# A change to a kernel

A Trainium2 kernel in raw Bass. Each change is traced through the code before it is run; then its result is given, and at the end why.

## The inputs

The reference program's inputs, by name, type and shape:

~~~text
L0_attn_x: float32 [4, 2048, 512]
L0_attn_mu_r: float32 [512]
L0_attn_mu_k: float32 [512]
L0_attn_mu_v: float32 [512]
L0_attn_wkv_w: float32 [512]
L0_attn_wkv_u: float32 [512]
L0_attn_Wr: float32 [512, 512]
L0_attn_Wk: float32 [512, 512]
L0_attn_Wv: float32 [512, 512]
L0_attn_Wo: float32 [512, 512]
L0_ffn_W1: float32 [2048, 512]
L0_ffn_W2: float32 [512, 2048]
L0_ffn_W3: float32 [2048, 512]
~~~

## The kernel

This version passes the check below. Parts that the changes do not touch are left out, as marked.

~~~python
from contextlib import ExitStack
import concourse.bass as bass
import numpy as np
from concourse import mybir
B, T, C, H = 4, 2048, 512, 2048
P = 128
N = 512
PAIRS = B * T // (2 * N)
PAIRS_PER_ROW = T // (2 * N)
KT = C // P
TT = N // P
FT = H // P
EPS = 1e-5
START = -1e38
R_UNITS = 6 * KT
MIX_AHEAD = 3
W2_LOADS = 4
# ... lines 18 to 54 left out
SPLIT_AT = {u: n for n, u in enumerate(SPLITS)}
RAWS = first_raws()
RAW_AT = {u: n for n, u in enumerate(RAWS)}
# ... lines 58 to 60 left out
RAW_TURN = [RAW_SLOT[:m].count(slot) for m, slot in enumerate(RAW_SLOT)]
# ... lines 62 to 67 left out
SLOTS = 3
HIDB = 4
# ... lines 70 to 81 stand in the diff
    ALU, ACT = mybir.AluOpType, mybir.ActivationFunctionType
    def dram(name, shape):
# ... lines 84 to 90 left out
    turned = dram("turned", [FT, P, C])
    ctx = ExitStack()
    with ctx:
        def sb(name, shape, dt=f32, stack=ctx):
            return stack.enter_context(nc.sbuf_tensor(name, shape, dt))
        def sem(name):
            return ctx.enter_context(nc.semaphore(name))
        gamma = [ctx.enter_context(nc.psum_tensor(f"gamma{i}", [P, N], f32)) for i in range(3)]
        alpha = ctx.enter_context(nc.psum_tensor("alpha", [P, N], f32))
        acc = [ctx.enter_context(nc.psum_tensor(f"acc{i}", [P, C], f32)) for i in range(TT)]
# ... lines 101 to 110 left out
        with ExitStack() as early:
            fly = [sb(f"fly{i}", [P, FT, C], f32, early) for i in range(2)]
# ... lines 113 to 117 left out
        kvr = [None, sb("kvr1", [P, 3, KT, N])]
# ... lines 119 to 121 left out
        with ExitStack() as early:
            had = sb("had", [P, 2, P], f32, early)
# ... lines 124 to 143 left out
        half = sb("half", [P, TT])
        carry = sb("carry", [P, KT, 3])
        carry_kept = sb("carry_kept", [P, 3])
        stats = sb("stats", [P, 2 * TT, 6])
        mean_var = sb("mean_var", [P, 2 * TT, 2])
        var_eps = sb("var_eps", [P, TT])
        mean_rstd = sb("mean_rstd", [P, 2, 2, TT])
        mixf = [step_buf[i][:, 0, :] for i in range(MIX_AHEAD)]
        mix = [mix_buf[i][:, 1:3, :] for i in range(MIX_AHEAD)]
# ... lines 153 to 155 left out
        def counted(name, n):
            s = sem(name)
            per[s.name] = n
            return s
        vec_loaded, had_loaded = sem("vec_loaded"), sem("had_loaded")
        x0_loaded = [sem(f"x0_loaded{i}") for i in range(4)]
        xt0_loaded = [sem(f"xt0_loaded{i}") for i in range(2)]
        raw_loaded = [sem(f"raw_loaded{i}") for i in range(RAW)]
        w2_loaded = [sem(f"w2_loaded{i}") for i in range(W2_LOADS)]
        turned_loaded = [sem(f"turned_loaded{i}") for i in range(W2_LOADS)]
        half_stored, turned_stored = sem("half_stored"), sem("turned_stored")
        w_stored = [sem(f"w_stored{i}") for i in range(3)]
        last_stored = sem("last_stored")
        v_stored = [sem(f"v_stored{i}") for i in range(2)]
        w_loaded = [sem(f"w_loaded{i}") for i in range(3)]
        last_loaded = sem("last_loaded")
        v_loaded = [sem(f"v_loaded{i}") for i in range(2)]
        hidb_loaded = [sem(f"hidb_loaded{i}") for i in range(HIDB)]
# ... lines 174 to 177 left out
        tok_stored = counted("tok_stored", 32)
# ... lines 179 to 181 left out
        w2_psum = sem("w2_psum")
        r_done = counted("r_done", R_UNITS)
        r_bank_done = counted("r_bank_done", 18)
        u_done = counted("u_done", 7 * FT)
        da_done, db_done = counted("da_done", ND), counted("db_done", ND)
        acc_a_tile, acc_b_tile = counted("acc_a_tile", TT - 1), counted("acc_b_tile", TT - 1)
        w2_copied = sem("w2_copied")
        split_hi = sem("split_hi")
        decay_made = sem("decay_made")
        mix_prev, mix_hi = counted("mix_prev", R_UNITS), counted("mix_hi", R_UNITS)
        kvr_ready = counted("kvr_ready", R_UNITS)
# ... lines 193 to 197 left out
        split_lo = sem("split_lo")
        sum_made = sem("sum_made")
        rstd_ready = counted("rstd_ready", 2)
        const_made = sem("const_made")
        pro_step = sem("pro_step")
# ... lines 203 to 212 left out
        stats_made, mean_var_made = counted("stats_made", 8), counted("mean_var_made", 8)
# ... lines 214 to 216 left out
        def wait(eng, s, t, k):
            value = t * per[s.name] + k
            if not isinstance(value, int) or value > 0:
                eng.wait_ge(s, value)
# ... lines 221 to 266 left out
        def _(sp):
# ... lines 268 to 279 left out
            def load_r(r, n):
                if isinstance(r, int) and r <= 1:
                    s, k = stored_in(("r", 9 + n % 3))
                    sp.wait_ge(s, k)
                if n < 3:
                    if isinstance(r, int) and r == 1:
                        s, k = stored_in(("u", FT - 1, n))
                        sp.wait_ge(s, k)
                    wait(sp, u_done, r - 1, 7 * (FT - 1) + 2 * n + 2)
                else:
                    wait(sp, r_done, r, n - 2)
                sp.dma_start(wring[n % 3][:, :, :].bitcast(f32), r_from(n)).then_inc(w_loaded[n % 3], 16)
            def load_u(s, j, i):
# ... lines 293 to 304 left out
                else:
                    wait(sp, r_done, s, R_UNITS - 2 + i)
# ... lines 307 to 350 left out
            def load_rows(r, q):
                if q:
                    wait(sp, stats_made, r, 2 * q)
                else:
                    wait(sp, stats_made, r - 1, 8)
# ... lines 356 to 361 left out
            def store_tokens(r, h):
                wait(sp, rstd_ready, r, h + 1)
                sp.dma_start(token_rows[h].rearrange("a (q p t) -> p a q t", q=2, t=2),
                             mean_rstd[:, h, :, :].rearrange("p a (q t) -> p a q t", t=2)).then_inc(tok_stored, 16)
# ... lines 366 to 373 stand in the diff
                    sp.wait_ge(split_lo, max(freed_by(RAWS[m]) for m in range(len(RAWS)) if RAW_SLOT[m] >= 4) + 1)
                if h:
# ... lines 376 to 379 left out
            def store_out(s, h):
                wait(sp, out_ready, s, TT * (h + 1))
                sp.dma_start(rows(out, s, h), res[:, :, :]).then_inc(out_stored, 16)
            def first_half(s, j):
# ... lines 384 to 387 left out
                if not is_last(s):
# ... lines 389 to 392 left out
                    if j in (6, 10):
                        store_tokens(s + 1, (j - 6) // 4)
# ... lines 395 to 426 left out
            def down_step(s, n):
# ... lines 428 to 448 left out
                if not is_last(s):
                    if n + 3 < R_UNITS:
                        load_r(s + 1, n + 3)
                    else:
                        load_u(s + 1, 0, n + 3 - R_UNITS)
# ... lines 454 to 459 left out
            def load_raw(m):
                name = RAWS[m]
                if name[0] == "r":
                    source = w_units["kvr"[name[1] // KT]][name[1] % KT]
                elif name[0] == "d":
                    kind, i = DOWN_A[name[1]]
                    source = turned[i] if kind == "w2" else w_units["wo"][i]
                    if kind == "w2":
                        sp.wait_ge(turned_stored, 16 * W2_LOADS)
                else:
                    source = w_units[name[0]][name[1]]
                if held_before(m) is not None:
                    sp.wait_ge(split_lo, freed_by(held_before(m)) + 1)
                slot = RAW_SLOT[m]
                sp.dma_start(raw[slot][:, :], source).then_inc(raw_loaded[slot], 16)
            raws = [0]
            def store_split(unit):
                n = SPLIT_AT[unit]
                sp.wait_ge(split_lo, n + 1)
                to = r_from(unit[1]) if unit[0] == "r" else d_from(DOWN_A[unit[1]]) if unit[0] == "d" \
                    else u_from(unit[1], unit[2])
                sp.dma_start(to, split_place(unit).bitcast(f32)).then_inc(stored_in(unit)[0], 16)
                reach = RAW_AT["d", 1] if unit[0] == "r" else len(RAWS)
                while raws[0] < reach and freed_by(held_before(raws[0])) <= n:
                    load_raw(raws[0])
                    raws[0] += 1
            def first_up_step(j):
                for i in down_splits(j):
                    store_split(("d", i))
                first_half(0, j)
                store_split(("u", j, 3))
                if j:
                    store_hidden_b(0, j - 1)
                for i in range(3):
                    if j + 1 < FT:
                        store_split(("u", j + 1, i))
                    else:
                        next_units(0, j, i)
            def load_w2(i):
                tiles = slice(i * FT // W2_LOADS, (i + 1) * FT // W2_LOADS)
                sp.dma_start(fly[0][:, tiles, :],
                             w_units["w2"][tiles].rearrange("j p c -> p j c")).then_inc(w2_loaded[i], 16)
            def store_half_turned(i):
                tiles = FT // W2_LOADS
                sp.wait_ge(w2_copied, tiles * (i + 1))
                sp.dma_start(half_turned[i * tiles * P:(i + 1) * tiles * P, :].rearrange("(j p) c -> p j c", p=P),
                             fly[1][:, i * tiles:(i + 1) * tiles, :]).then_inc(half_stored, 16)
            def load_half_turned(i):
                if i == 0:
                    sp.wait_ge(w2_psum, FT)
                    sp.wait_ge(half_stored, 16 * W2_LOADS)
                tiles = slice(i * FT // W2_LOADS, (i + 1) * FT // W2_LOADS)
                sp.dma_start(fly[0][:, tiles, :], half_turned.rearrange("(q l) c -> q l c", l=FT)[:, tiles, :])\
                    .then_inc(turned_loaded[i], 16)
            def store_turned(i):
                tiles = slice(i * FT // W2_LOADS, (i + 1) * FT // W2_LOADS)
                sp.wait_ge(w2_copied, FT + tiles.stop)
                sp.dma_start(turned[tiles].rearrange("j p c -> p j c"), fly[1][:, tiles, :]).then_inc(turned_stored, 16)
            def load_rows_first(q):
                sp.dma_start(x0[:, 2 * q:2 * q + 2, :], x[q * 2 * P:(q + 1) * 2 * P, :]
                             .rearrange("(p t) c -> p t c", t=2)).then_inc(x0_loaded[q], 16)
            def load_columns_first(h):
                sp.dma_start(xt[:, :, 1 + h * N:1 + (h + 1) * N],
# ... lines 523 to 562 stand in the diff
                for j in range(FT):
                    if is_first(s):
                        first_up_step(j)
                    else:
                        up_step(s, j)
                if is_first(s):
                    for i in down_splits(FT):
                        store_split(("d", i))
                    load_u(1, 0, 3)
                for n in range(R_UNITS):
                    down_step(s, n)
            over_pairs(sp, pair)
            for tt in range(TT):
                wait(sp, out_ready, PAIRS - 1, TT + tt + 1)
                sp.dma_start(out[((2 * PAIRS - 1) * TT + tt) * P:((2 * PAIRS - 1) * TT + tt + 1) * P, :],
                             res[:, tt, :]).then_inc(out_stored, 16)
            wait(sp, out_stored, PAIRS - 1, 16 + 16 * TT)
        @block.gpsimd
        def _(pool):
            def inverse_root(r, h):
                wait(pool, var_ready, r, h + 1)
                wait(pool, tok_stored, r - 1, 16 * (h + 1))
                pool.tensor_tensor(mean_rstd[:, h, 1, :], var_eps[:, :], half[:, :], ALU.pow).then_inc(rstd_ready, 1)
            def lo(unit):
                pool.wait_ge(split_hi, SPLIT_AT[unit] + 1)
                to = split_place(unit)
                pool.tensor_tensor(to[:, 1, :], split_source(unit), to[:, 0, :].bitcast(f32), ALU.subtract)\
                    .then_inc(split_lo, 1)
            def make_sums(j):
# ... lines 592 to 595 left out
                if j == 0:
                    pool.wait_ge(w2_psum, 2 * FT)
# ... lines 598 to 602 left out
                pool.tensor_tensor(sums[:, 0, :], sums[:, 1, :], w1[:, near], ALU.subtract).then_inc(sum_made, 1)
                pool.wait_ge(sum_made, 4 * j + 3)
# ... lines 605 to 615 stand in the diff
            for j in range(FT):
                for i in down_splits(j):
                    lo(("d", i))
                lo(("u", j, 3))
                if j + 1 < FT:
                    make_sums(j + 1)
                    for i in range(3):
                        lo(("u", j + 1, i))
                if j in (5, 9):
                    inverse_root(1, (j - 5) // 4)
            for i in down_splits(FT):
                lo(("d", i))
            with pool.Fori(2, PAIRS) as r:
                inverse_root(r, 0)
                inverse_root(r, 1)
        @block.tensor
        def _(pe):
            def wait_split(unit):
                pe.wait_ge(split_lo, SPLIT_AT[unit] + 1)
            def up_weights(s, j, i):
                if is_first(s):
                    wait_split(("u", j, i))
                elif i == 3:
# ... lines 639 to 667 left out
            def product(s, j, piece):
# ... lines 669 to 672 left out
                if piece == 1:
                    if j == 0:
                        wait(pe, xs_hi, s, 7)
                        wait(pe, xs_lo, s, 7)
                        wait(pe, kvr_ready, s, R_UNITS - 3)
                    elif j == 1:
                        wait(pe, kvr_ready, s, R_UNITS)
                    else:
                        wait(pe, gate_b_sum, s, j - 1)
                elif piece == 2:
                    if j == 0:
                        wait(pe, kvr_ready, s, R_UNITS - 2)
                    else:
                        wait(pe, gate_a_sum, s, j)
                elif piece == 5:
                    if j == 0:
                        wait(pe, kvr_ready, s, R_UNITS - 1)
# ... lines 690 to 708 left out
            def down_a(s, i, tiles):
# ... lines 710 to 713 left out
                for tt in tiles:
                    if i == 0:
                        wait(pe, out_ready, s - 1, TT + tt + 1)
# ... lines 717 to 733 left out
            def up_step(s, j):
# ... lines 735 to 750 left out
                if j in EXTRA_AT:
                    down_a(s, EXTRA_AT[j], range(TT))
            def r_unit(r, n):
                g, kt = divmod(n, KT)
                w = r_weights(r, n)
                m_in = mix[n % MIX_AHEAD]
                wait(pe, mix_hi, r, n + 1)
                wait(pe, mix_lo, r, n + 1)
                for m in range(KT):
                    if kt == 0 and g:
                        wait(pe, kvr_ready, r, KT * (g - 1) + m + 1)
                    elif kt == 0:
                        if m == 0:
                            wait(pe, ha_full, r - 1, FT)
                        elif m == 1:
# ... lines 766 to 773 left out
                    if m == KT - 1:
                        last.then_inc(r_done, 1)
                    elif kt == KT - 1:
                        last.then_inc(r_bank_done, 1)
            def turn_across_tiles():
                for j in range(FT):
                    pe.wait_ge(turned_loaded[j * W2_LOADS // FT], 16)
# ... lines 781 to 797 stand in the diff
                down_a(s, ND - 2, range(TT))
                if not is_last(s):
                    r_unit(s + 1, 0)
                down_a(s, ND - 1, range(TT))
                if not is_last(s):
                    for n in range(1, 4):
                        r_unit(s + 1, n)
                for i in range(ND):
                    down_b(s, i)
                    if not is_last(s):
                        r_unit(s + 1, 4 + i)
            pe.wait_ge(w2_copied, 2 * FT)
            over_pairs(pe, pair)
        @block.scalar
        def _(act):
            def mix_first(r, n):
                g, kt = divmod(n, KT)
                h, q = divmod(g, 3)
                if n == 0:
                    wait(act, shift_ready, r, 1)
                if q == 0 and kt % 2 == 0:
                    wait(act, xt_ready, r, 2 * h + kt // 2 + 1)
                if n >= MIX_AHEAD:
                    wait(act, mix_lo, r, n + 1 - MIX_AHEAD)
                elif n < 2:
                    wait(act, gate_a, r - 1, FT - 1 + n)
                else:
                    wait(act, lin_b_sum, r - 1, FT)
                act.activation(mixf[n % MIX_AHEAD], xt[:, kt, h * N:(h + 1) * N], ACT.Copy,
                               scale=one_less_mu[:, q, kt:kt + 1]).then_inc(mix_prev, 1)
            def mix_second(r, n):
                wait(act, mix_full, r, n + 1)
                if n >= MIX_AHEAD:
                    wait(act, r_done, r, n + 1 - MIX_AHEAD)
                elif n < 2:
                    wait(act, gate_b, r - 1, FT - 1 + n)
                else:
                    wait(act, hb_full, r - 1, FT)
                act.activation(mix[n % MIX_AHEAD][:, 0, :], mixf[n % MIX_AHEAD], ACT.Copy).then_inc(mix_hi, 1)
            def evacuate(r, g):
                h, q = divmod(g, 3)
                for m in range(KT):
                    if m < KT - 1:
                        wait(act, r_bank_done, r, 3 * g + m + 1)
                    else:
                        wait(act, r_done, r, KT * (g + 1))
                    if q == 0 and m == 0:
                        wait(act, att_full, r - 1, KT * (h + 1))
                    act.activation(kvr[h][:, q, m, :], r_bank[m][:, :], ACT.Tanh if q == 2 else ACT.Copy,
                                   scale=0.5 if q == 2 else 1.0).then_inc(kvr_ready, 1)
            def copy_sum(s, j, piece, to):
                wait(act, u_done, s, 7 * j + PIECES.index(piece) + 1)
                bank = gamma[(j + 2) % 3] if piece == 5 else gamma[j % 3]
                act.activation(to, bank[:, :], ACT.Copy).then_inc(u_copied, 1)
            def gate_b_tanh(s, j):
                wait(act, gate_b_sum, s, j + 1)
                wait(act, fb_stored, s, 16 * j)
                act.activation(fb, u_two[j % 2], ACT.Tanh, scale=0.5).then_inc(tanh_b, 1)
            def gate_a_tanh(s, j):
                wait(act, gate_a_sum, s, j + 1)
                if j >= 2:
                    wait(act, ha_lo, s, DOWN_A.index(("w2", j - 2)) + 1)
                act.activation(fa[j % 2], p_one[j % 2], ACT.Tanh, scale=0.5).then_inc(tanh_a, 1)
            def hidden_a_hi(s, i):
# ... lines 862 to 870 left out
                act.activation(hid[i % SLOTS][:, 0, :], fa[c % 2] if kind == "w2" else attf[:, :],
                               ACT.Copy).then_inc(ha_hi, 1)
            def hidden_b_hi(s, i):
# ... lines 874 to 878 left out
                act.activation(hid[(i + ND) % SLOTS][:, 0, :], hidb[i % HIDB][:, :], ACT.Copy).then_inc(hb_hi, 1)
            def rectified(r, w):
                wait(act, exp_arg, r, 2 * w + 2)
                act.activation(e_one[:, :, :], z[:, :, :], ACT.Relu).then_inc(wkv_exp, 1)
                act.activation(e_two[:, :, :], z[:, :, :], ACT.Relu, scale=-1.0).then_inc(wkv_exp, 1)
            def exponentials(r, w):
                for i, of in enumerate((e_one, e_two)):
                    wait(act, wkv_exp, r, 4 * w + i + 1)
                    act.activation(of[:, :, :], of[:, :, :], ACT.Exp, scale=-1.0).then_inc(wkv_exp, 1)
# ... lines 888 to 894 stand in the diff
                        wait(act, xt_ready, r, 4)
                    wait(act, u_done, r - 1, 7 * FT)
                    kt, h = {0: (0, 0), 1: (2, 0), 5: (2, 1)}[i]
                    of = xt[:, kt:kt + 2, 1 + h * N:1 + (h + 1) * N]
                else:
                    wait(act, xs_made, r, {3: 1, 2: 2, 4: 3, 6: 4}[i])
                    of = right_f[:, i, :, :]
                act.activation(to, of, ACT.Copy).then_inc(xs_hi, 1)
            def split_high(unit):
                before = previous_in_place(unit)
                if unit[0] != "u" or unit[2] in (0, 3):
                    wait_raw(act, unit if unit[0] != "u" else ("w1" if unit[2] == 0 else "w3", unit[1]))
                else:
                    act.wait_ge(sum_made, 4 * (unit[1] + 1))
                if before is not None:
                    act.wait_ge(*stored_in(before))
                if unit[0] == "r" and before is not None:
                    wait(act, r_done, 0, unit[1] - 2)
                if unit[0] == "u":
                    if unit[1]:
                        wait(act, u_done, 0, 7 * (unit[1] - 1) + min(2 * unit[2] + 2, 7))
                    elif unit[2] < 3:
                        wait(act, r_done, 0, R_UNITS - 2 + unit[2])
                if unit[0] == "d" and before is not None:
                    wait(act, da_done, 0, unit[1] - 1)
                act.activation(split_place(unit)[:, 0, :], split_source(unit), ACT.Copy).then_inc(split_hi, 1)
            def up_step(s, j):
# ... lines 922 to 925 left out
                if j == 0 or j == 1:
                    if j == 0:
                        wait(act, r_done, s, R_UNITS)
# ... lines 929 to 963 left out
            def turn(s):
# ... lines 965 to 967 left out
                if is_first(s):
                    for i in down_splits(FT):
                        split_high(("d", i))
                gate_b_tanh(s, FT - 1)
                if not last:
                    mix_second(s + 1, 0)
                hidden_a_hi(s, ND - 1)
                if not last:
                    mix_first(s + 1, 1)
                    mix_first(s + 1, 2)
                    mix_second(s + 1, 1)
                    mix_second(s + 1, 2)
                    mix_first(s + 1, 3)
            def down_step(s, n):
                with_r, with_d = not is_last(s), not (isinstance(s, int) and s < 0)
                r = s + 1
                if with_r:
                    if n % KT == KT - 1:
                        evacuate(r, n // KT)
                    if n + MIX_AHEAD < R_UNITS:
                        mix_second(r, n + MIX_AHEAD)
                    if n + MIX_AHEAD + 1 < R_UNITS:
                        mix_first(r, n + MIX_AHEAD + 1)
                if with_d:
                    if 1 <= n < 1 + ND:
                        hidden_b_hi(s, n - 1)
                    if n == WKV_LAST_AT + 1:
                        rectified(s, 7)
# ... lines 996 to 1008 stand in the diff
            act.activation(decay[:, :], exp_w[:, :], ACT.Copy, scale=-1.0).then_inc(decay_made, 1)
# ... lines 1010 to 1034 stand in the diff
                        act.activation(fly[1][:, i, :], acc[i % TT][:, :], ACT.Copy).then_inc(w2_copied, 1)
                if n + 3 >= R_UNITS:
                    split_high(("u", 0, n + 3 - R_UNITS))
            def pair(s):
                for j in range(FT):
                    up_step(s, j)
                turn(s)
                for n in range(R_UNITS):
                    down_step(s, n)
            over_pairs(act, pair)
        @block.vector
        def _(dve):
            def wide(a):
                return a.broadcast_to([P, 2, N])
            def token_stats(r, h, q):
                first = isinstance(r, int) and r == 0
                if first:
                    dve.wait_ge(x0_loaded[2 * h + q], 16)
                else:
                    wait(dve, x_loaded, r - 1, 16 * (2 * h + q + 1))
                for t in range(2):
                    dve.bn_stats(stats[:, 4 * h + 2 * q + t, :],
                                 x0[:, 4 * h + 2 * q + t, :] if first else xrow[:, t, :]).then_inc(stats_made, 1)
            def token_mean_var(h, q):
                for t in range(2):
                    i = 4 * h + 2 * q + t
                    dve.bn_aggr(mean_var[:, i, :], stats[:, i, :]).then_inc(mean_var_made, 1)
            def add_eps(r, h):
                tiles = slice(TT * h, TT * h + TT)
                wait(dve, mean_var_made, r, TT * h + TT)
                wait(dve, tok_stored, r - 1, 16 * (h + 1))
                dve.tensor_copy(mean_rstd[:, h, 0, :], mean_var[:, tiles, 0]).then_inc(mean_copied, 1)
                wait(dve, mean_copied, r, h + 1)
                if h:
                    wait(dve, rstd_ready, r, h)
                dve.tensor_scalar(var_eps[:, :], mean_var[:, tiles, 1], EPS, None, ALU.add).then_inc(var_ready, 1)
            def columns(h, pair):
                return xt[:, 2 * pair:2 * pair + 2, 1 + h * N:1 + (h + 1) * N]
            def centre(r, h, pair):
                if pair == 0:
                    if isinstance(r, int) and r == 0:
                        dve.wait_ge(xt0_loaded[h], 16)
                    else:
                        wait(dve, xt_loaded, r - 1, 64)
                    wait(dve, tok_loaded, r, 16 * (h + 1))
                a = columns(h, pair)
# ... lines 1081 to 1087 stand in the diff
            def shift(r):
                dve.tensor_scalar(xt[:, :, 0:1], xt[:, :, 2 * N:2 * N + 1],
                                  keep[:, bass.ds(r, 1)], None, ALU.mult).then_inc(shift_ready, 1)
            def mix_item(r, n):
                g, kt = divmod(n, KT)
                h, q = divmod(g, 3)
                f = mixf[n % MIX_AHEAD]
                wait(dve, mix_prev, r, n + 1)
                dve.scalar_tensor_tensor(f, xt[:, kt, 1 + h * N:1 + (h + 1) * N], vec[:, q, kt:kt + 1], f,
                                         ALU.mult, ALU.add).then_inc(mix_full, 1)
            def mix_rest(r, n):
                f, m = mixf[n % MIX_AHEAD], mix[n % MIX_AHEAD]
                wait(dve, mix_hi, r, n + 1)
                if n == 2:
                    wait(dve, fb_stored, r - 1, 16 * FT)
                dve.tensor_tensor(m[:, 1, :], f, m[:, 0, :].bitcast(f32), ALU.subtract).then_inc(mix_lo, 1)
            def right_made(r, i):
                ak, bk = (xt[:, 0:2, 1 + h * N:1 + (h + 1) * N] for h in range(2))
                ak_far, bk_far = (xt[:, 2:4, 1 + h * N:1 + (h + 1) * N] for h in range(2))
                t_one, t_two, t_three, t_four = (right_f[:, k, :, :] for k in (3, 2, 4, 6))
                if i == 0:
                    wait(dve, u_done, r - 1, 7 * FT)
                    if isinstance(r, int) and r == 0:
                        dve.wait_ge(turned_stored, 16 * W2_LOADS)
                    wait(dve, xt_ready, r, 4)
                if i == 0:
                    dve.tensor_tensor(t_one, bk, ak, ALU.subtract).then_inc(xs_made, 1)
                elif i == 1:
                    wait(dve, xs_made, r, 1)
                    dve.tensor_tensor(t_two, bk_far, t_one, ALU.subtract).then_inc(xs_made, 1)
                elif i == 2:
# ... lines 1119 to 1122 left out
            def right_lo(r, k):
                i = RIGHT_ORDER[k]
                wait(dve, xs_hi, r, k + 1)
                if k < 3:
                    kt, h = {0: (0, 0), 1: (2, 0), 5: (2, 1)}[i]
                    of = xt[:, kt:kt + 2, 1 + h * N:1 + (h + 1) * N]
                else:
                    wait(dve, xs_made, r, 4)
                    of = right_f[:, i, :, :]
                dve.tensor_tensor(xs_low[:, i, :, :], of, xs_high[:, i, :, :].bitcast(f32), ALU.subtract)\
                    .then_inc(xs_lo, 1)
            def wkv(r, w_item, stage):
# ... lines 1135 to 1227 left out
            def recurrence(s, j, slot):
                w_item, stage = divmod(3 * j + slot, 8)
                wkv(s, 1 + w_item, stage)
            def normalisation(r, j):
                if j == 0:
                    wait(dve, mix_full, r - 1, R_UNITS)
# ... lines 1234 to 1243 left out
            def up_step(s, j):
# ... lines 1245 to 1260 left out
                if j in (2, 4, 6, 8) and not is_last(s):
                    wait(dve, stats_made, s + 1, j)
                gate_a_applied(s, j)
                if j in (2, 4, 6, 8) and not is_last(s):
                    token_mean_var((j - 2) // 4, (j - 2) // 2 % 2)
            def turn(s):
                last = is_last(s)
                if not last:
                    mix_item(s + 1, 0)
                hidden_a(s, FT - 1)
                gate_b_applied(s, FT - 1)
                if not last:
                    mix_rest(s + 1, 0)
                hidden_b(s, FT - 1)
                hidden_a_lo(s, ND - 1)
                if not last:
                    mix_item(s + 1, 1)
                    mix_item(s + 1, 2)
                    mix_rest(s + 1, 1)
                    mix_rest(s + 1, 2)
                    mix_item(s + 1, 3)
            def add_residual(s, h, tiles):
                for tt in tiles:
                    if tt < TT - 1:
# ... lines 1285 to 1288 left out
                        wait(dve, res_loaded, s, 16 * (h + 1))
                    dve.tensor_tensor(res[:, tt, :], res[:, tt, :], acc[tt][:, :], ALU.add).then_inc(out_ready, 1)
# ... lines 1291 to 1296 stand in the diff
                    if n + MIX_AHEAD < R_UNITS:
                        mix_rest(r, n + MIX_AHEAD)
                if with_d:
                    if 1 <= n < 1 + ND:
                        hidden_b_lo(s, n - 1)
# ... lines 1302 to 1321 stand in the diff
            dve.wait_ge(pro_step, 4)
            dve.memset(keep[:, 0:PAIRS + 1:PAIRS_PER_ROW], 0.0).then_inc(pro_step, 1)
# ... lines 1324 to 1328 left out
            for q in range(2):
                token_stats(0, 0, q)
                dve.wait_ge(stats_made, 2 * q + 2)
                token_mean_var(0, q)
            add_eps(0, 0)
# ... lines 1334 to 1355 stand in the diff
                for j in range(FT):
                    up_step(s, j)
                turn(s)
                for n in range(R_UNITS):
                    down_step(s, n)
                add_residual(s, 1, range(TT))
            over_pairs(dve, pair)
HIDB_TURNS = [len(range(i, ND, HIDB)) for i in range(HIDB)]
def _square_units(w):
    return np.ascontiguousarray(w.T).reshape(KT, P, C)
def _up_units(w):
    return np.ascontiguousarray(w.reshape(P, FT, KT, P).transpose(1, 3, 2, 0)).reshape(FT, P, KT * P)
def kernel(L0_attn_x, L0_attn_mu_r, L0_attn_mu_k, L0_attn_mu_v, L0_attn_wkv_w, L0_attn_wkv_u,
# ... lines 1369 to 1371 left out
    weights = {
        "k": _square_units(np.asarray(L0_attn_Wk)), "v": _square_units(np.asarray(L0_attn_Wv)),
        "r": _square_units(np.asarray(L0_attn_Wr)), "wo": _square_units(np.asarray(L0_attn_Wo)),
        "w1": _up_units(np.asarray(L0_ffn_W1)), "w3": _up_units(np.asarray(L0_ffn_W3)),
        "w2": np.ascontiguousarray(np.asarray(L0_ffn_W2).T).reshape(FT, P, C),
    }
    vectors = np.stack([np.asarray(v).reshape(KT, P).T for v in
                        (L0_attn_mu_k, L0_attn_mu_v, L0_attn_mu_r, L0_attn_wkv_w, L0_attn_wkv_u)], axis=1)
    hadamard = [np.ones((1, 1), np.float32)]
# ... lines 1381 to 1389 left out
        "hadamard": np.ascontiguousarray(np.stack([hadamard[-1], across_tiles], axis=1), np.float32),
# ... lines 1391 to 1398 left out
~~~

## The check

Each version is built for the chip and then run in the instruction-level simulator with its race detector on. The run must end, and the outputs must be finite and agree with the reference within bounds. A version can fail by a data race, a semaphore race, a deadlock, NaN or inf, wrong values, a read of memory that it has not written, or a refusal by the build. The simulator fills memory that was never written with NaN and refuses most reads of bytes that still belong to an earlier tile.

## Change 1, to the kernel above

~~~diff
--- before.py
+++ after.py
@@ -70,12 +70,14 @@
 ADD_A_AT = {1: (0, 1), 2: (2, 3)}
 CENTRE_AT, SCALE_AT = {3: 0, 5: 1}, {4: 0, 6: 1}
 WKV_LAST_AT, WKV_FIRST_AT = 3, 11
-MADE_AT = {8: 0, 10: 1, 12: 2, 14: 3}
-HIGH_AT = {8: 0, 9: 1, 10: 2, 11: 3, 13: 4, 15: 5, 17: 6}
-LOW_AT = {9: 0, 11: 1, 13: 2, 16: 3, 19: 4, 20: 5, 21: 6}
-FIRST_MADE_AT = {n: n - 13 for n in range(13, 17)}
-FIRST_HIGH_AT = {n: n - 13 for n in range(13, 20)}
-FIRST_LOW_AT = {n: n - 17 for n in range(17, 24)}
+MADE_AT = {8: (0,), 10: (1,), 12: (2,), 14: (3,)}
+HIGH_AT = {8: (0,), 9: (1,), 10: (2,), 11: (3,), 13: (4,), 15: (5,), 17: (6,)}
+LOW_AT = {9: (0,), 11: (1,), 13: (2,), 16: (3,), 19: (4,), 20: (5,), 21: (6,)}
+PASS_ONE_AFTER, PASS_TWO_AFTER = 8, 14
+FIRST_CENTRE_AT, FIRST_SCALE_AT = {4: 0, 6: 1}, {5: 0, 7: 1}
+FIRST_MADE_AT = {16: (0, 1), 17: (2,), 18: (3,)}
+FIRST_HIGH_AT = {15: (0,), 16: (1,), 17: (2, 3), 18: (4,), 19: (5,), 20: (6,)}
+FIRST_LOW_AT = {18: (0,), 19: (1,), 20: (2,), 21: (3,), 22: (4, 5), 23: (6,)}
 LAST_RING = 5
 def build(nc, x, x_t, w_units, vectors, hadamard, out):
     f32, f32r = mybir.dt.float32, mybir.dt.float32r
@@ -366,8 +368,8 @@
             def load_tokens(r, h):
                 if h:
                     wait(sp, xt_ready, r, 2)
-                else:
-                    wait(sp, tok_stored, r, 16)
+                if h == 0 or isinstance(r, int) and r == 0:
+                    wait(sp, tok_stored, r, 16 * (h + 1))
                 sp.dma_start(tok[:, :, :], token_rows[h].partition_broadcast(P)).then_inc(tok_loaded, 16)
             def load_residual(s, h):
                 if is_first(s) and h == 0:
@@ -523,40 +525,48 @@
                              x_t[0:P, :].rearrange("p (k n) -> p k n", k=KT)[:, :, h * N:(h + 1) * N])\
                     .then_inc(xt0_loaded[h], 16)
             def first_down_step(n):
-                if n < 12:
+                if n < PASS_ONE_AFTER:
                     store_split(("r", n))
                 if n == 1:
+                    load_w2(0)
+                if n == 2:
+                    load_columns_first(1)
+                if n == 3:
+                    load_w2(1)
+                    store_tokens(0, 1)
+                if n == 4:
                     load_tokens(0, 1)
-                if n < W2_LOADS:
-                    store_half_turned(n)
-                if W2_LOADS < n <= 2 * W2_LOADS:
-                    load_half_turned(n - W2_LOADS - 1)
-                if n == 11:
+                    load_w2(2)
+                if n == 5:
+                    load_w2(3)
+                if n == PASS_ONE_AFTER:
+                    for i in range(PASS_ONE_AFTER, 12):
+                        store_split(("r", i))
+                    for i in range(W2_LOADS):
+                        store_half_turned(i)
+                if 12 <= n + 3 < R_UNITS:
+                    load_r(0, n + 3)
+                if 0 <= n - PASS_ONE_AFTER - 1 < W2_LOADS:
+                    load_half_turned(n - PASS_ONE_AFTER - 1)
+                if n == PASS_TWO_AFTER:
                     for i in range(W2_LOADS):
                         store_turned(i)
-                if 12 <= n + 3 < R_UNITS:
-                    load_r(0, n + 3)
                 if n + 3 >= R_UNITS:
                     store_split(("u", 0, n + 3 - R_UNITS))
             load_rows_first(0)
             load_rows_first(1)
             sp.dma_start(vec[:, :, :], vectors).then_inc(vec_loaded, 16)
             load_columns_first(0)
-            sp.dma_start(had[:, :, :], hadamard).then_inc(had_loaded, 16)
             for m in range(2):
                 load_raw(m)
-            load_rows_first(2)
-            load_rows_first(3)
+            sp.dma_start(had[:, :, :], hadamard).then_inc(had_loaded, 16)
             store_tokens(0, 0)
-            load_w2(0)
             load_tokens(0, 0)
             for m in range(2, RAW):
                 load_raw(m)
             raws[0] = RAW
-            for i in range(1, W2_LOADS):
-                load_w2(i)
-            load_columns_first(1)
-            store_tokens(0, 1)
+            load_rows_first(2)
+            load_rows_first(3)
             for n in range(R_UNITS):
                 first_down_step(n)
             def pair(s):
@@ -605,11 +615,10 @@
                 pool.tensor_tensor(sums[:, 3, :], w1[:, far], sums[:, 0, :], ALU.subtract).then_inc(sum_made, 1)
             pool.wait_ge(const_made, 1)
             inverse_root(0, 0)
-            lo(("r", 0))
-            lo(("r", 1))
-            inverse_root(0, 1)
-            for n in range(2, 12):
+            for n in range(12):
                 lo(("r", n))
+                if n == 3:
+                    inverse_root(0, 1)
             make_sums(0)
             for i in range(3):
                 lo(("u", 0, i))
@@ -781,17 +790,20 @@
                     pe.wait_ge(w2_copied, FT + j + 1 - TT)
                     pe.matmul(acc[j % TT][:, :], had[:, 1, :], fly[0][:, j, :], start=True, stop=True)\
                         .then_inc(w2_psum, 1)
-            pe.wait_ge(had_loaded, 16)
-            for j in range(FT):
-                pe.wait_ge(w2_loaded[j * W2_LOADS // FT], 16)
-                if j >= TT:
-                    pe.wait_ge(w2_copied, j + 1 - TT)
-                pe.matmul(acc[j % TT][:, :], had[:, 0, :], fly[0][:, j, :], start=True, stop=True).then_inc(w2_psum, 1)
-            for n in range(12):
+            def turn_within_tiles():
+                pe.wait_ge(had_loaded, 16)
+                for j in range(FT):
+                    pe.wait_ge(w2_loaded[j * W2_LOADS // FT], 16)
+                    if j >= TT:
+                        pe.wait_ge(w2_copied, j + 1 - TT)
+                    pe.matmul(acc[j % TT][:, :], had[:, 0, :], fly[0][:, j, :], start=True, stop=True)\
+                        .then_inc(w2_psum, 1)
+            for n in range(R_UNITS):
                 r_unit(0, n)
-            turn_across_tiles()
-            for n in range(12, R_UNITS):
-                r_unit(0, n)
+                if n == PASS_ONE_AFTER:
+                    turn_within_tiles()
+                if n == PASS_TWO_AFTER:
+                    turn_across_tiles()
             def pair(s):
                 for j in range(FT):
                     up_step(s, j)
@@ -888,7 +900,7 @@
             def right_hi(r, k):
                 i = RIGHT_ORDER[k]
                 if isinstance(r, int) and r == 0:
-                    act.wait_ge(turned_stored, 16 * W2_LOADS)
+                    act.wait_ge(w2_psum, 2 * FT)
                 to = xs_high[:, i, :, :]
                 if k < 3:
                     if k == 0:
@@ -996,13 +1008,13 @@
                     if n == WKV_LAST_AT + 2:
                         exponentials(s, 7)
                 if with_r:
-                    if n == WKV_FIRST_AT + 1:
+                    if with_d and n == WKV_FIRST_AT + 1:
                         rectified(r, 0)
-                    if n == WKV_FIRST_AT + 2:
+                    if with_d and n == WKV_FIRST_AT + 2:
                         exponentials(r, 0)
                     high_at = HIGH_AT if with_d else FIRST_HIGH_AT
-                    if n in high_at:
-                        right_hi(r, high_at[n])
+                    for k in high_at.get(n, ()):
+                        right_hi(r, k)
             act.wait_ge(vec_loaded, 16)
             act.activation(exp_w[:, :], vec[:, 3, :], ACT.Exp).then_inc(decay_made, 1)
             act.wait_ge(decay_made, 1)
@@ -1010,25 +1022,28 @@
             act.wait_ge(const_made, 2)
             split_high(("r", 0))
             split_high(("r", 1))
-            for j in range(FT):
-                if j == 4:
-                    mix_first(0, 0)
-                act.wait_ge(w2_psum, j + 1)
-                act.activation(fly[1][:, j, :], acc[j % TT][:, :], ACT.Copy,
-                               scale=0.5 / float(np.sqrt(H))).then_inc(w2_copied, 1)
-                if 4 <= j < 4 + MIX_AHEAD:
-                    if j - 3 < MIX_AHEAD:
-                        mix_first(0, j - 3)
-                    mix_second(0, j - 4)
-                elif j == 4 + MIX_AHEAD:
-                    split_high(("r", 2))
-                elif j == 5 + MIX_AHEAD:
-                    mix_first(0, MIX_AHEAD)
+            mix_first(0, 0)
+            mix_first(0, 1)
+            split_high(("r", 2))
+            mix_second(0, 0)
+            mix_second(0, 1)
+            mix_first(0, 2)
+            mix_second(0, 2)
+            mix_first(0, 3)
             for n in range(R_UNITS):
                 down_step(-1, n)
                 if n + 3 < 12:
                     split_high(("r", n + 3))
-                if n == 11:
+                if n == PASS_ONE_AFTER:
+                    for j in range(FT):
+                        act.wait_ge(w2_psum, j + 1)
+                        act.activation(fly[1][:, j, :], acc[j % TT][:, :], ACT.Copy,
+                                       scale=0.5 / float(np.sqrt(H))).then_inc(w2_copied, 1)
+                        if j == 3:
+                            rectified(0, 0)
+                        if j == 9:
+                            exponentials(0, 0)
+                if n == PASS_TWO_AFTER:
                     act.wait_ge(half_stored, 16 * W2_LOADS)
                     for i in range(FT):
                         act.wait_ge(w2_psum, FT + i + 1)
@@ -1081,7 +1096,7 @@
                 dve.tensor_tensor(a, a, wide(tok[:, 0:1, :]), ALU.subtract).then_inc(centred, 1)
             def scale(r, h, pair):
                 wait(dve, centred, r, 2 * h + pair + 1)
-                if h == 0 and pair == 1:
+                if h == 0 and pair == 1 and not (isinstance(r, int) and r == 0):
                     wait(dve, tok_stored, r, 32)
                 a = columns(h, pair)
                 dve.tensor_tensor(a, a, wide(tok[:, 1:2, :]), ALU.mult).then_inc(xt_ready, 1)
@@ -1291,6 +1306,16 @@
             def down_step(s, n):
                 with_r, with_d = not is_last(s), not (isinstance(s, int) and s < 0)
                 r = s + 1
+                if not with_d and n == PASS_ONE_AFTER + 1:
+                    for stage in range(3, 7):
+                        wkv(r, 0, stage)
+                if not with_d and n in (1, 2):
+                    dve.wait_ge(stats_made, 4 + 2 * n)
+                    token_mean_var(1, n - 1)
+                if not with_d and n < 2:
+                    token_stats(0, 1, n)
+                if not with_d and n == 2:
+                    add_eps(0, 1)
                 if with_r:
                     if n + MIX_AHEAD + 1 < R_UNITS:
                         mix_item(r, n + MIX_AHEAD + 1)
@@ -1302,20 +1327,26 @@
                     if n in ADD_A_AT:
                         add_residual(s, 0, ADD_A_AT[n])
                 if with_r:
-                    if n in CENTRE_AT:
-                        centre(r, 1, CENTRE_AT[n])
-                    if n in SCALE_AT:
-                        scale(r, 1, SCALE_AT[n])
+                    centre_at, scale_at = (CENTRE_AT, SCALE_AT) if with_d else (FIRST_CENTRE_AT, FIRST_SCALE_AT)
+                    if n in centre_at:
+                        centre(r, 1, centre_at[n])
+                    if n in scale_at:
+                        scale(r, 1, scale_at[n])
                 if with_d and 0 <= n - WKV_LAST_AT < 8:
                     wkv(s, 7, n - WKV_LAST_AT)
                 if with_r:
-                    if 0 <= n - WKV_FIRST_AT < 8:
+                    if with_d and 0 <= n - WKV_FIRST_AT < 8:
                         wkv(r, 0, n - WKV_FIRST_AT)
+                    if not with_d and n == PASS_ONE_AFTER:
+                        wkv(r, 0, 0)
+                        wkv(r, 0, 1)
+                    if not with_d and n == PASS_ONE_AFTER + 4:
+                        wkv(r, 0, 7)
                     made_at, low_at = (MADE_AT, LOW_AT) if with_d else (FIRST_MADE_AT, FIRST_LOW_AT)
-                    if n in made_at:
-                        right_made(r, made_at[n])
-                    if n in low_at:
-                        right_lo(r, low_at[n])
+                    for i in made_at.get(n, ()):
+                        right_made(r, i)
+                    for k in low_at.get(n, ()):
+                        right_lo(r, k)
             dve.memset(half[:, :], -0.5).then_inc(const_made, 1)
             for table, value in ((keep, 1.0), (keep3, 1.0), (reset3, 0.0), (carry, 0.0)):
                 dve.memset(table[:], value).then_inc(pro_step, 1)
@@ -1334,22 +1365,19 @@
             dve.wait_ge(vec_loaded, 16)
             dve.tensor_scalar(one_less_mu[:, :, :], vec[:, 0:3, :], -1.0, 1.0, ALU.mult, ALU.add)\
                 .then_inc(const_made, 1)
-            for q in range(2):
-                token_stats(0, 1, q)
-                dve.wait_ge(stats_made, 2 * q + 6)
-                token_mean_var(1, q)
-            add_eps(0, 1)
             dve.wait_ge(decay_made, 2)
             dve.wait_ge(pro_step, 8)
-            for pair in range(2):
-                centre(0, 0, pair)
-                scale(0, 0, pair)
-            for n in range(MIX_AHEAD):
-                mix_item(0, n)
-                if n:
-                    mix_rest(0, n - 1)
-            mix_rest(0, MIX_AHEAD - 1)
-            mix_item(0, MIX_AHEAD)
+            centre(0, 0, 0)
+            scale(0, 0, 0)
+            mix_item(0, 0)
+            mix_item(0, 1)
+            mix_rest(0, 0)
+            centre(0, 0, 1)
+            scale(0, 0, 1)
+            mix_rest(0, 1)
+            mix_item(0, 2)
+            mix_rest(0, 2)
+            mix_item(0, 3)
             for n in range(R_UNITS):
                 down_step(-1, n)
             def pair(s):
~~~

### Trace

1. Hunks in order.
- Schedule tables become tuples. The first-pair tables move and `PASS_ONE_AFTER, PASS_TWO_AFTER = 8, 14` appear.
- `load_tokens`: row 0 waits on `tok_stored` directly for both halves.
- SP `first_down_step` and prologue: W2 loads, half stores and reloads, second-half rows and columns and token traffic move (`fly`, `x0`, `xt`, `tok`).
- Pool: `inverse_root(0, 1)` moves after `lo(("r", 3))`.
- PE: the passes run after r units 8 and 14 (`acc`, `had`, `fly[0]`).
- ACT `right_hi`: `turned_stored` becomes `w2_psum` 2*FT.
- ACT: first `rectified`/`exponentials` move into pass one; the prologue is rewritten.
- DVE `scale`: the `tok_stored` 32 wait goes for r = 0.
- DVE `down_step`: wkv stages, second-half stats and `add_eps` move; the prologue is interleaved.

2. Does the new mix prologue cycle? ACT issues first 0, first 1, split r2, second 0, second 1, first 2, second 2, first 3. `mix_first(0, 0)` and `(0, 1)` need `xt_ready` 1, from DVE's first `scale`. DVE's `mix_item` 0 and 1 raise `mix_full` to 2, which frees both seconds. `mix_rest` 0 needs `mix_hi` 1. DVE then scales pair 1, so `xt_ready` 2 frees `mix_first` 2 (kt = 2), and `mix_item` 2 frees `mix_second` 2. `mix_first` 3 needs `mix_lo` 1. It runs through.

3. Second-half statistics. At n = 0 DVE does stats for q 0, reaching 6. At n = 1, `dve.wait_ge(stats_made, 6)`, mean/var, then q 1, reaching 8. At n = 2 it waits for 8, does mean/var, then `add_eps(0, 1)` with `mean_var_made` 8 and `rstd_ready` 1. Pool's second root follows `lo(r3)`, whose `split_high` is in ACT n = 0. SP n = 3 stores tokens after `rstd_ready` 2. The counts meet.

4. Does dropping the `scale` wait expose `token_rows` or `tok`? SP n = 4 now waits `tok_stored` 32 itself and `xt_ready` 2 before overwriting `tok`. `xt_ready` 2 is the second first-half scale, the last read of the first rows. DVE n = 4 centres on `tok_loaded` 32, and `load_columns_first(1)` is issued at n = 2 with its own `xt0_loaded[1]`. That removed wait is replaced.

5. Pass one. PE finishes r unit 8, then waits on `had_loaded` and `w2_loaded`, all issued by SP n = 5. ACT n = 8 needs `mix_first` 12: `xt_ready` 3, given by DVE n = 5 `scale`, and `mix_lo` 10, DVE n = 6. It also splits r11, needing r8 stored (SP n = 8's first store) and `r_done` 9. It then copies: j = 0..3, `rectified(0, 0)` waits `exp_arg` 2, from DVE n = 8 stages 0 and 1. k and v of the first half were evacuated at ACT n = 3 and 7. `exponentials` follow at j = 9, before DVE n = 9 stages 3 to 6. No DVE wait feeds PE's pass, so no cycle shows.

6. Is stage 2 lost? The printed calls give stages 0, 1, then 3 to 6, then 7. The body of `wkv` is left out. In the steady table `rectified` goes with slot 1 and `exponentials` with slot 2, which fits a slot where DVE only lets ACT work. It cannot be closed from the printed lines; it stays a secondary doubt.

7. Pass two. SP n = 8 waits for 16 copies and stores four half tiles; n = 9 loads r12 after `r_done` 10 and starts reloading with `half_stored` 64; n = 12 loads r15 after `r_done` 13 and issues the fourth reload. PE reaches `turn_across_tiles` after unit 14. ACT n = 14 needs `r_done` 15 and `mix_lo` 16 (DVE n = 12), then copies into `fly[1]` after `half_stored` 64. SP n = 14 stores at `w2_copied` 20, 24, 28, 32. No cycle appears. Both passes sit inside r groups (unit 8 is g 2, kt 0; unit 14 is g 3, kt 2), but the steady `pair` already interleaves `down_b` with `r_unit`, so `acc` and `r_bank` must be separate banks, eight in all with `gamma` and `alpha`.

8. Which buffers lie on `fly`? `fly` is entered in `early`: 2 x 16 x 512 x 4 = 64 KiB, `fly[0]` at 0 to 32 and `fly[1]` at 32 to 64 relative. The block closes and `kvr = [None, sb("kvr1", [P, 3, KT, N])]` comes soon after, 24 KiB, while `kvr[0]` is kept for elsewhere. Lines 113 to 117 are left out. `xs_high` has seven blocks of [2, N], 28 KiB; `xs_low` likewise. `right_f` is indexed by the same sparse 2, 3, 4, 6, and `right_lo` reads `right_f[:, i]` to write `xs_low[:, i]`, which looks like one buffer. If those two precede `kvr1`, it starts at 56 KiB and its first 8 KiB (q = 0) covers `fly[1]` tiles 12 to 15. That layout is inferred, not printed.

9. What ordered `kvr[1]` behind the stores from `fly[1]`? In the old code ACT met `act.wait_ge(turned_stored, 16 * W2_LOADS)` in `right_hi` at n = 13, and only at n = 15 ran `evacuate(r, 3)`, which writes `kvr[1][:, 0, m, :]`. So every later ACT write followed the stores.

10. Now ACT copies `fly[1]` after n = 14, and n = 15 begins with `evacuate(r, 3)`, ahead of `right_hi(r, 0)`. Its waits are `r_bank_done` 10 to 12, `r_done` 16, and `att_full` at r - 1, which is not positive. `r_done` 16 comes from PE unit 15, gated by `mix_hi`, `mix_lo` and the load of r15 issued at SP n = 12. None follows `turned_stored`. The wait that replaces it in `right_hi` is `w2_psum` 2*FT, which speaks for PE's reads of `fly[0]`, not for `store_turned`'s reads of `fly[1]`.

11. Could another engine carry it? DVE waits `turned_stored` in `right_made(r, 0)`, now at n = 16; mix 15 was finished at DVE n = 11 and 12. SP issues `store_turned(3)` after `w2_copied` 32, but issue is not completion: the Trainium skill's DMA page says only the full semaphore count shows that a transfer has finished. So the DMA read of `fly[1]` tiles 12 to 15 and ACT's write of `kvr[1]` are unordered on any shared bytes.

12. Remaining places. `right_hi` k = 0 at n = 15 writes `xs_high`, first 28 KiB, inside `fly[0]`; PE's last read gives `w2_psum` 32, so that access closes. `right_hi` k = 3..6 need `xs_made` 1, 2, 3, 4, made at DVE n = 16, 16, 17, 18, before ACT n = 17 to 20. `right_lo` from n = 18 follows DVE's own `turned_stored` wait. Stages 3 to 7 of the first wkv also lost the old cover of DVE's `turned_stored` wait at n = 13; their buffers are not printed.

13. Weighing: waits and counts run to the end, so a deadlock is unlikely, barring stage 2. The main fault is the narrowed ACT guard, which also covered `kvr[1]`. Its overlap with `fly[1]` rests on an inferred layout, but the placement of `kvr1` right after `fly` supports it. The forecast is a data race between `store_turned(3)` and `evacuate(0, 3)`.

Verdict before the run: it fails with a data race (chance of passing: 36 in 100).

### Result

The version failed with a data race.

~~~text
RaceCondition: Single-core race (core 0)
WRITE(kvr1) without proper synchronization with prior op READ(fly1) that updates turned_stored to 64, but this WRITE only waited on turned_stored >= 0. The prior op is SDMA packets on HWDGE queue of SP (qSPDynamicHW) engines 0,1,2,3,4,5,6,7,8,9,10,11,12,13,14,15 (#62 on engine 0).
Prior Instruction I-162 :  SP DMACopy wait:S[w2_copied]>=32 out=[dt.float32@turned_set+786432:[[512, 128], [65536, 4], [1, 512]]] in=[dt.float32@fly1_set+6144:[[8192, 128], [512, 4], [1, 512]]] queue=qSPDynamicHW mode=Copy oob_is_err=True cce_op=AluOpType.bypass single_packet=False ant_dge_precooked=True  update:S[turned_stored]+=16
Current Instruction I-19481 : ACT Activation wait:S[r_bank_done]>=10 out=[dt.float32@kvr1_set:[[6144, 128], [1, 512]]] in=[dt.float32@gamma0_set:[[512, 128], [1, 512]], 0, 1, 0] func=ActivationFunctionType.Copy  update:S[kvr_ready]++1
~~~

## Trying a fix

Steps 9 to 11 found it: I-162 is `store_turned(3)`, reading `fly1` from element 6144 (tile 12); I-19481 is `evacuate(0, 3)` writing `kvr1`. ACT needs `turned_stored` 64 before that write; after the pass-two copies, one wait also covers every later ACT write.

~~~diff
--- before.py
+++ after.py
@@ -1049,4 +1049,5 @@
                         act.wait_ge(w2_psum, FT + i + 1)
                         act.activation(fly[1][:, i, :], acc[i % TT][:, :], ACT.Copy).then_inc(w2_copied, 1)
+                    act.wait_ge(turned_stored, 16 * W2_LOADS)
                 if n + 3 >= R_UNITS:
                     split_high(("u", 0, n + 3 - R_UNITS))
~~~

Four stores of 16 give exactly 64, and ACT meets this wait before n = 15. SP reaches those stores after `load_r(0, 17)` at `r_done` 15, which precedes pass two, and needs only `w2_copied` 32, so no cycle forms. The remaining risk is a hidden race: wkv stages 3 to 7 lost DVE's earlier wait, and their buffers are not printed. The message shows unit 15 done, so DVE has passed stages 3 to 6 without a report. Chance of passing: 80 in 100.

The patched version passed the check.

The run confirms that one ACT wait closes the race and that no second fault stops the check; it was not run on a chip. The patch cures the fault, since 64 is the full count of all four stores. It gives up running `right_hi` beside those stores. In the text before that run, "unit 15 done" is false: `r_bank_done` 10 marks only its m = 0 group; `r_done` 16 marks the unit. What it concludes about DVE still holds, because that group already follows PE's wait for `mix_lo` 16, which DVE raises at n = 12.

## Why change 1 failed

The rule comes from the message: an engine's write that follows a DMA's read of the same bytes must be ordered behind that read, and the full count of the semaphore that the DMA raises gives that order, by its own wait or through another engine that waited. Before the change, ACT met that wait in `right_hi` at n = 13, ahead of `evacuate` at n = 15.

A chip could be harmed too: by the Trainium skill's DMA page only the full count shows that a DMA has finished, so the store could still be reading `fly[1]` and `turned` could receive attention data in place of weights; not run.

The trace in hindsight. The forecast was right. Steps 9 to 11 decided it. Step 13 calls the narrowed ACT guard the main fault, which is only half of it: the guard also moved behind `evacuate(r, 3)`, so undoing the narrowing alone would not order this write.

Step 5 says "No DVE wait feeds PE's pass". False: PE tile 8 waits for `w2_copied` 8 + 1 - 4 = 5, and ACT's fifth copy follows `rectified(0, 0)`, which waits for `exp_arg` 2 from DVE. No cycle follows from it.

Step 8 rested on left-out lines. The message confirms that `kvr1` and tiles 12 to 15 of `fly1` share bytes; the exact 56 KiB start stays inferred.

Step 6's doubt over stage 2, and step 12's over `wkv` buffers, cannot be closed from the printed lines. The patched version leaves both as they were and passed, so neither is a fault that the check finds.

To carry over. When a wait on a DMA's completion is moved later or replaced by one on an engine's count, list every later access that must follow that DMA and that the old wait also covered, on that engine or on another that is ordered behind it: writes to the DMA's source bytes, buffers that reuse them included, and reads or writes of its destination. Check that each is still ordered after the full count.
